# Layer-1 conv output gate: half-array projection into PSUM banks 6 and 7, and its sigmoid evacuation

A Trainium2 kernel in raw Bass, reviewed for correctness before it was run.

## The reference

~~~python
import numpy as np
import jax
import jax.numpy as jnp
def _softmax(x, axis=-1):
    return jax.nn.softmax(x, axis=axis)
def _gelu(x):
    return jax.nn.gelu(x, approximate=True)
def _silu(x):
    return jax.nn.silu(x)
def _sigmoid(x):
    return jax.nn.sigmoid(x)
def _layernorm(x, axis=-1, eps=1e-05):
    m = jnp.mean(x, axis=axis, keepdims=True)
    v = jnp.var(x, axis=axis, keepdims=True)
    return (x - m) / jnp.sqrt(v + eps)
def _scatter_add(tgt, idx, src, axis=0):
    return tgt.at[idx].add(src)
def _segment_sum(src, seg, n):
    return jax.ops.segment_sum(src, seg, n)
kernel_name = 'mk_metaformer_d2_conv_nhwc128_r4_13f1d5'
def setup_inputs(seed: int=0):
    np.random.seed(seed)
    _w = jnp.asarray
    def _rec_inputs():
        import jax
        import jax.numpy as jnp
        _gk = jax.random.key(seed)
        x = -0.000125 + 0.9999 * jax.random.normal(jax.random.fold_in(_gk, 1), (1, 128, 128, 32), jnp.float32)
        return x
    x = _rec_inputs()
    def _L0_conv_setup():
        import jax, jax.numpy as jnp
        import numpy as np
        EPS = 1e-05
        def _layernorm(x, w, b):
            mu = jnp.mean(x, axis=-1, keepdims=True)
            var = jnp.mean(jnp.square(x - mu), axis=-1, keepdims=True)
            return (x - mu) * jax.lax.rsqrt(var + EPS) * w + b
        key = jax.random.key(seed)
        ks = jax.random.split(key, 8)
        B, N, D = (1, 128, 32)
        x = jax.random.normal(ks[0], (B, N, N, D), dtype=jnp.float32)
        mask = jnp.round(jax.random.uniform(ks[1], (B, N, N), dtype=jnp.float32) * 0.6 + 0.4)
        ln1_w = jnp.ones((D,), jnp.float32)
        ln1_b = jnp.zeros((D,), jnp.float32)
        ln2_w = jnp.ones((D // 2,), jnp.float32)
        ln2_b = jnp.zeros((D // 2,), jnp.float32)
        sd = 1.0 / np.sqrt(D)
        pi_w = jax.random.normal(ks[2], (D, D), jnp.float32) * sd
        pi_b = jnp.zeros((D,), jnp.float32)
        gi_w = jax.random.normal(ks[3], (D, D), jnp.float32) * sd
        gi_b = jnp.ones((D,), jnp.float32)
        sd2 = 1.0 / np.sqrt(D // 2)
        po_w = jax.random.normal(ks[4], (D // 2, D), jnp.float32) * sd2
        po_b = jnp.zeros((D,), jnp.float32)
        go_w = jax.random.normal(ks[5], (D // 2, D), jnp.float32) * sd2
        go_b = jnp.ones((D,), jnp.float32)
        return {'x': x, 'mask': mask, 'ln1_w': ln1_w, 'ln1_b': ln1_b, 'pi_w': pi_w, 'pi_b': pi_b, 'gi_w': gi_w, 'gi_b': gi_b, 'ln2_w': ln2_w, 'ln2_b': ln2_b, 'po_w': po_w, 'po_b': po_b, 'go_w': go_w, 'go_b': go_b}
    _L0_conv_all = _L0_conv_setup()
    _L0_conv_in = {k: v for k, v in _L0_conv_all.items() if k in ('mask', 'ln1_w', 'ln1_b', 'pi_w', 'pi_b', 'gi_w', 'gi_b', 'ln2_w', 'ln2_b', 'po_w', 'po_b', 'go_w', 'go_b')}
    del _L0_conv_all
    def _L0_ffn_setup():
        import jax, jax.numpy as jnp
        import numpy as np
        BN_EPS = 1e-05
        key = jax.random.key(seed)
        k1, k2, k3 = jax.random.split(key, 3)
        B, T, I, H = (16, 512, 32, 32)
        x = jax.random.normal(k1, (B, T, I), dtype=jnp.float32)
        W = jax.random.normal(k2, (H, I), dtype=jnp.float32) * (1.0 / np.sqrt(I))
        V = jnp.linalg.qr(jax.random.normal(k3, (H, H), dtype=jnp.float32))[0]
        gamma = jnp.ones((H,), dtype=jnp.float32)
        beta = jnp.zeros((H,), dtype=jnp.float32)
        return {'x': x, 'W': W, 'V': V, 'gamma': gamma, 'beta': beta}
    _L0_ffn_all = _L0_ffn_setup()
    _L0_ffn_in = {k: v for k, v in _L0_ffn_all.items() if k in ('W', 'V', 'gamma', 'beta')}
    del _L0_ffn_all
    def _L1_conv_setup():
        import jax, jax.numpy as jnp
        import numpy as np
        EPS = 1e-05
        def _layer_norm(x, w, b):
            mu = jnp.mean(x, axis=-1, keepdims=True)
            var = jnp.var(x, axis=-1, keepdims=True)
            return (x - mu) * jax.lax.rsqrt(var + EPS) * w + b
        key = jax.random.key(seed)
        ks = jax.random.split(key, 8)
        B, N, CZ, CH = (1, 128, 32, 32)
        s = 0.02
        return {'z': jax.random.normal(ks[0], (B, N, N, CZ), dtype=jnp.float32), 'mask': jnp.ones((B, N, N), dtype=jnp.float32), 'ln_in_w': jnp.ones((CZ,), jnp.float32), 'ln_in_b': jnp.zeros((CZ,), jnp.float32), 'w_ap': jax.random.normal(ks[1], (CZ, CH), jnp.float32) * s, 'b_ap': jnp.zeros((CH,), jnp.float32), 'w_ag': jax.random.normal(ks[2], (CZ, CH), jnp.float32) * s, 'b_ag': jnp.ones((CH,), jnp.float32), 'w_bp': jax.random.normal(ks[3], (CZ, CH), jnp.float32) * s, 'b_bp': jnp.zeros((CH,), jnp.float32), 'w_bg': jax.random.normal(ks[4], (CZ, CH), jnp.float32) * s, 'b_bg': jnp.ones((CH,), jnp.float32), 'ln_out_w': jnp.ones((CH,), jnp.float32), 'ln_out_b': jnp.zeros((CH,), jnp.float32), 'w_z': jax.random.normal(ks[5], (CH, CZ), jnp.float32) * s, 'b_z': jnp.zeros((CZ,), jnp.float32), 'w_g': jax.random.normal(ks[6], (CZ, CZ), jnp.float32) * s, 'b_g': jnp.ones((CZ,), jnp.float32)}
    _L1_conv_all = _L1_conv_setup()
    _L1_conv_in = {k: v for k, v in _L1_conv_all.items() if k in ('mask', 'ln_in_w', 'ln_in_b', 'w_ap', 'b_ap', 'w_ag', 'b_ag', 'w_bp', 'b_bp', 'w_bg', 'b_bg', 'ln_out_w', 'ln_out_b', 'w_z', 'b_z', 'w_g', 'b_g')}
    del _L1_conv_all
    def _L1_ffn_setup():
        import jax, jax.numpy as jnp
        import numpy as np
        B, N, D, C, E, K = (8, 2048, 32, 32, 8, 2)
        key = jax.random.key(seed)
        k0, k1, k2 = jax.random.split(key, 3)
        x = jax.random.normal(k0, (B, N, D), dtype=jnp.float32)
        router_w = jax.random.normal(k1, (D, E), dtype=jnp.float32) * 0.05
        router_b = jnp.zeros((E,), dtype=jnp.float32)
        expert_w = jax.random.normal(k2, (E, D, C), dtype=jnp.float32) * (1.0 / np.sqrt(D))
        expert_b = jnp.zeros((E, C), dtype=jnp.float32)
        return {'x': x, 'router_w': router_w, 'router_b': router_b, 'expert_w': expert_w, 'expert_b': expert_b}
    _L1_ffn_all = _L1_ffn_setup()
    _L1_ffn_in = {k: v for k, v in _L1_ffn_all.items() if k in ('router_w', 'router_b', 'expert_w', 'expert_b')}
    del _L1_ffn_all
    return {'x': x, 'L0_conv_mask': _L0_conv_in['mask'], 'L0_conv_ln1_w': _L0_conv_in['ln1_w'], 'L0_conv_ln1_b': _L0_conv_in['ln1_b'], 'L0_conv_pi_w': _L0_conv_in['pi_w'], 'L0_conv_pi_b': _L0_conv_in['pi_b'], 'L0_conv_gi_w': _L0_conv_in['gi_w'], 'L0_conv_gi_b': _L0_conv_in['gi_b'], 'L0_conv_ln2_w': _L0_conv_in['ln2_w'], 'L0_conv_ln2_b': _L0_conv_in['ln2_b'], 'L0_conv_po_w': _L0_conv_in['po_w'], 'L0_conv_po_b': _L0_conv_in['po_b'], 'L0_conv_go_w': _L0_conv_in['go_w'], 'L0_conv_go_b': _L0_conv_in['go_b'], 'L0_ffn_W': _L0_ffn_in['W'], 'L0_ffn_V': _L0_ffn_in['V'], 'L0_ffn_gamma': _L0_ffn_in['gamma'], 'L0_ffn_beta': _L0_ffn_in['beta'], 'L1_conv_mask': _L1_conv_in['mask'], 'L1_conv_ln_in_w': _L1_conv_in['ln_in_w'], 'L1_conv_ln_in_b': _L1_conv_in['ln_in_b'], 'L1_conv_w_ap': _L1_conv_in['w_ap'], 'L1_conv_b_ap': _L1_conv_in['b_ap'], 'L1_conv_w_ag': _L1_conv_in['w_ag'], 'L1_conv_b_ag': _L1_conv_in['b_ag'], 'L1_conv_w_bp': _L1_conv_in['w_bp'], 'L1_conv_b_bp': _L1_conv_in['b_bp'], 'L1_conv_w_bg': _L1_conv_in['w_bg'], 'L1_conv_b_bg': _L1_conv_in['b_bg'], 'L1_conv_ln_out_w': _L1_conv_in['ln_out_w'], 'L1_conv_ln_out_b': _L1_conv_in['ln_out_b'], 'L1_conv_w_z': _L1_conv_in['w_z'], 'L1_conv_b_z': _L1_conv_in['b_z'], 'L1_conv_w_g': _L1_conv_in['w_g'], 'L1_conv_b_g': _L1_conv_in['b_g'], 'L1_ffn_router_w': _L1_ffn_in['router_w'], 'L1_ffn_router_b': _L1_ffn_in['router_b'], 'L1_ffn_expert_w': _L1_ffn_in['expert_w'], 'L1_ffn_expert_b': _L1_ffn_in['expert_b']}
def reference(x, L0_conv_mask, L0_conv_ln1_w, L0_conv_ln1_b, L0_conv_pi_w, L0_conv_pi_b, L0_conv_gi_w, L0_conv_gi_b, L0_conv_ln2_w, L0_conv_ln2_b, L0_conv_po_w, L0_conv_po_b, L0_conv_go_w, L0_conv_go_b, L0_ffn_W, L0_ffn_V, L0_ffn_gamma, L0_ffn_beta, L1_conv_mask, L1_conv_ln_in_w, L1_conv_ln_in_b, L1_conv_w_ap, L1_conv_b_ap, L1_conv_w_ag, L1_conv_b_ag, L1_conv_w_bp, L1_conv_b_bp, L1_conv_w_bg, L1_conv_b_bg, L1_conv_ln_out_w, L1_conv_ln_out_b, L1_conv_w_z, L1_conv_b_z, L1_conv_w_g, L1_conv_b_g, L1_ffn_router_w, L1_ffn_router_b, L1_ffn_expert_w, L1_ffn_expert_b):
    import jax
    import jax.numpy as jnp
    def _L0_conv_ref(x, mask, ln1_w, ln1_b, pi_w, pi_b, gi_w, gi_b, ln2_w, ln2_b, po_w, po_b, go_w, go_b):
        import jax, jax.numpy as jnp
        import numpy as np
        EPS = 1e-05
        def _layernorm(x, w, b):
            mu = jnp.mean(x, axis=-1, keepdims=True)
            var = jnp.mean(jnp.square(x - mu), axis=-1, keepdims=True)
            return (x - mu) * jax.lax.rsqrt(var + EPS) * w + b
        h = _layernorm(x, ln1_w, ln1_b)
        pi_out = h @ pi_w + pi_b
        gi_logits = h @ gi_w + gi_b
        g = pi_out * jax.nn.sigmoid(gi_logits) * mask[..., None]
        a1, b1, a2, b2 = jnp.split(g, 4, axis=-1)
        x1 = jnp.einsum('bikd,bjkd->bijd', a1, b1)
        x2 = jnp.einsum('bkid,bkjd->bijd', a2, b2)
        t = jnp.concatenate([x1, x2], axis=-1)
        t = _layernorm(t, ln2_w, ln2_b)
        po_out = t @ po_w + po_b
        go_logits = t @ go_w + go_b
        return po_out * jax.nn.sigmoid(go_logits) * mask[..., None]
    def _L0_ffn_ref(x, W, V, gamma, beta):
        import jax, jax.numpy as jnp
        import numpy as np
        BN_EPS = 1e-05
        B, T, H = (x.shape[0], x.shape[1], W.shape[0])
        Wx = jnp.einsum('bti,hi->bth', x, W)
        flat = Wx.reshape(B * T, H)
        mean = jnp.mean(flat, axis=0)
        var = jnp.var(flat, axis=0)
        Wx = ((flat - mean) * jax.lax.rsqrt(var + BN_EPS) * gamma + beta).reshape(B, T, H)
        Vt = V.T
        def step(yt, wx_t):
            yt = jax.nn.sigmoid(wx_t + yt @ Vt)
            return (yt, yt)
        y0 = jnp.zeros((B, H), dtype=Wx.dtype)
        _, ys = jax.lax.scan(step, y0, jnp.swapaxes(Wx, 0, 1))
        return jnp.swapaxes(ys, 0, 1)
    def _L1_conv_ref(z, mask, ln_in_w, ln_in_b, w_ap, b_ap, w_ag, b_ag, w_bp, b_bp, w_bg, b_bg, ln_out_w, ln_out_b, w_z, b_z, w_g, b_g):
        import jax, jax.numpy as jnp
        import numpy as np
        EPS = 1e-05
        def _layer_norm(x, w, b):
            mu = jnp.mean(x, axis=-1, keepdims=True)
            var = jnp.var(x, axis=-1, keepdims=True)
            return (x - mu) * jax.lax.rsqrt(var + EPS) * w + b
        m = mask[..., None]
        zn = _layer_norm(z, ln_in_w, ln_in_b)
        a = m * jax.nn.sigmoid(zn @ w_ag + b_ag) * (zn @ w_ap + b_ap)
        b = m * jax.nn.sigmoid(zn @ w_bg + b_bg) * (zn @ w_bp + b_bp)
        p = jnp.einsum('bikc,bjkc->bijc', a, b)
        x = _layer_norm(p, ln_out_w, ln_out_b) @ w_z + b_z
        g = jax.nn.sigmoid(zn @ w_g + b_g)
        return x * g
    def _L1_ffn_ref(x, router_w, router_b, expert_w, expert_b):
        import jax, jax.numpy as jnp
        import numpy as np
        B, N, D, C, E, K = (8, 2048, 32, 32, 8, 2)
        router_probs = jax.nn.softmax(x @ router_w + router_b, axis=-1)
        top_p, top_i = jax.lax.top_k(router_probs, K)
        top_p = top_p / jnp.sum(top_p, axis=-1, keepdims=True)
        expert_out = jnp.einsum('bnd,edc->bnec', x, expert_w) + expert_b
        gathered = jnp.take_along_axis(expert_out, top_i[..., None], axis=2)
        return jnp.einsum('bnk,bnkc->bnc', top_p, gathered)
    def _gn(v, G=32, eps=1e-05):
        B_, H_, W_, C_ = v.shape
        g = v.reshape(B_, H_, W_, G, C_ // G)
        m = jnp.mean(g, axis=(1, 2, 4), keepdims=True)
        s = jnp.var(g, axis=(1, 2, 4), keepdims=True)
        return ((g - m) / jnp.sqrt(s + eps)).reshape(v.shape)
    def _ln_c(v, eps=1e-06):
        m = jnp.mean(v, axis=-1, keepdims=True)
        s = jnp.var(v, axis=-1, keepdims=True)
        return (v - m) / jnp.sqrt(s + eps)
    def _ln_t(v, eps=1e-05):
        m = jnp.mean(v, axis=-1, keepdims=True)
        s = jnp.var(v, axis=-1, keepdims=True)
        return (v - m) / jnp.sqrt(s + eps)
    def _to_tokens(v):
        B_, H_, W_, C_ = v.shape
        return v.reshape(B_, H_ * W_, C_)
    def _from_tokens(t, like):
        return t.reshape(like.shape)
    x = x + _L0_conv_ref(_ln_c(x), L0_conv_mask, L0_conv_ln1_w, L0_conv_ln1_b, L0_conv_pi_w, L0_conv_pi_b, L0_conv_gi_w, L0_conv_gi_b, L0_conv_ln2_w, L0_conv_ln2_b, L0_conv_po_w, L0_conv_po_b, L0_conv_go_w, L0_conv_go_b)
    t = _to_tokens(x)
    t = t + _L0_ffn_ref(_ln_t(t), L0_ffn_W, L0_ffn_V, L0_ffn_gamma, L0_ffn_beta)
    x = _from_tokens(t, x)
    x = x + _L1_conv_ref(_ln_c(x), L1_conv_mask, L1_conv_ln_in_w, L1_conv_ln_in_b, L1_conv_w_ap, L1_conv_b_ap, L1_conv_w_ag, L1_conv_b_ag, L1_conv_w_bp, L1_conv_b_bp, L1_conv_w_bg, L1_conv_b_bg, L1_conv_ln_out_w, L1_conv_ln_out_b, L1_conv_w_z, L1_conv_b_z, L1_conv_w_g, L1_conv_b_g)
    t = _to_tokens(x)
    t = t + _L1_ffn_ref(_ln_t(t), L1_ffn_router_w, L1_ffn_router_b, L1_ffn_expert_w, L1_ffn_expert_b)
    x = _from_tokens(t, x)
    return x
_drawn_inputs = setup_inputs
def setup_inputs(seed=0):
    import zlib
    import numpy as np
    out = dict(_drawn_inputs(seed))
    spreads = {'L0_conv_ln1_w': (1.0, 0.2),
     'L0_conv_ln1_b': (0.0, 0.1),
     'L0_conv_pi_b': (0.0, 0.1),
     'L0_conv_gi_b': (1.0, 0.2),
     'L0_conv_ln2_w': (1.0, 0.2),
     'L0_conv_ln2_b': (0.0, 0.1),
     'L0_conv_po_b': (0.0, 0.1),
     'L0_conv_go_b': (1.0, 0.2),
     'L0_ffn_gamma': (1.0, 0.2),
     'L0_ffn_beta': (0.0, 0.1),
     'L1_conv_ln_in_w': (1.0, 0.6),
     'L1_conv_ln_in_b': (0.0, 0.1),
     'L1_conv_b_ap': (0.0, 0.1),
     'L1_conv_b_ag': (1.0, 0.6),
     'L1_conv_b_bp': (0.0, 0.1),
     'L1_conv_b_bg': (1.0, 0.6),
     'L1_conv_ln_out_w': (1.0, 0.2),
     'L1_conv_ln_out_b': (0.0, 0.1),
     'L1_conv_b_z': (0.0, 0.1),
     'L1_conv_b_g': (1.0, 0.6),
     'L1_ffn_router_b': (0.0, 0.1),
     'L1_ffn_expert_b': (0.0, 0.1)}
    factors = {'L1_conv_w_ag': 4.686, 'L1_conv_w_bg': 5.508, 'L1_conv_w_g': 3.034}
    for name, (base, spread) in spreads.items():
        noise = np.random.default_rng([zlib.crc32(name.encode()), seed]).standard_normal(out[name].shape)
        drawn = base * np.exp(spread * noise) if base else spread * noise
        out[name] = jnp.asarray(drawn.astype(out[name].dtype))
    for name, factor in factors.items():
        out[name] = (out[name] * factor).astype(out[name].dtype)
    return out
~~~

## The kernel before

This version passed the check below.

Parts that the change does not touch are left out, as marked.

~~~python
from contextlib import ExitStack
import concourse.bass as bass
from concourse import mybir
ALU = mybir.AluOpType
ACT = mybir.ActivationFunctionType
AX = mybir.AxisListType
F32 = mybir.dt.float32
BF16 = mybir.dt.bfloat16
I32 = mybir.dt.int32
P = 128
C = 32
D2 = C // 2
S = P // C
TILES = P // S
HALF = P // 2
GROUP = 4
GROUPS = TILES // GROUP
BANK = 512
EXPERTS = 8
CHUNK = 16
NCHUNKS = P * P // CHUNK
FIRST = 4
SWEPT = CHUNK - FIRST
EPS_LN = 1e-5
EPS_C = 1e-6
STEPS = 14
PICKED = 2
LOGIT_BANKS = (2, 3, 6, 7)
FOUND = ((0, 2), (0, 3), (1, 2), (2, 2), (3, 2), (1, 3), (2, 3), (3, 3))
RANKED = ((0, 2), (1, 2), (0, 3), (2, 2), (1, 3), (2, 3))
K3 = 3 * S * EXPERTS
Z_BANKS = (6, 7, 2, 3, 4, 5)
PAIRS = (0, 4, 6)
LOWEST = -3.0e38
SAME = 2.0 ** -22
ROOT = float(0x5F3759DF)
CUBIC = 0.375
RAW = {"A": (0, 64), "C": (64, 192), "G": (192, 224), "Z": (224, 256), "R": (256, 264),
       "W": (264, 296), "V": (296, 328), "gamma": (328, 329), "beta": (329, 330)}
NRAW = 330
RAW_O = (264, 328)
NROW = 328
LN_OF = {"A": 0, "C": 1, "G": 1, "Z": 2, "R": None}
def build(nc, a, out):
    ctx = ExitStack()
    with ctx:
        def sb(name, shape, dt=F32):
            return ctx.enter_context(nc.sbuf_tensor(name, shape, dt))
        def sem(name):
            return ctx.enter_context(nc.semaphore(name))
# ... lines 51 to 151 left out
        ps = ctx.enter_context(nc.psum_tensor("ps", [P, 8 * BANK], F32))
# ... lines 153 to 250 left out
        QUARTERS = 4
        QT = P // QUARTERS
        HALVES = 2
        HT = P // HALVES
# ... lines 255 to 425 left out
        def x2_q(q):
            return x2[:, :, :].rearrange("p (s q t) c -> p q s t c", q=QUARTERS, t=GROUP)[:, q, :, :, :]
        def in_parts(t, st, q):
            v = t.rearrange("p (S h q t) n -> p h q S t n", S=S, h=2, t=GROUP)
            return v[:, st, bass.ds(q, 1), :, :, :].rearrange("p a S t n -> p (a S) t n")
# ... lines 431 to 573 left out
        def _(sp):
# ... lines 575 to 607 left out
            sp.wait_ge(stored, 16 * GROUPS)
        def split_rows(eng, chained, lo, hi):
            c = slice(lo, hi)
            chained(eng, eng.tensor_copy(b_hi[:, c], b_full[:, c]))
# ... lines 612 to 627 left out
        def _(pool):
# ... lines 629 to 661 left out
            def mask_gated(pj, msk, chans, per):
                def f(g, s, early):
# ... lines 664 to 666 left out
                    for h in range(per):
# ... lines 668 to 670 left out
                        v = v[:, bass.ds(per * g + h, 1), :, :].rearrange("p a o k -> p (a o) k")
                        pool.tensor_tensor(v, v, m.to_broadcast([P, chans, n]), ALU.mult).then_inc(pj.masked, 1)
                return f
            def ln_weights(lo, hi, n):
                pool.tensor_copy(lhs_b[0:C, n, :], lnv[:, 2 * n + 1:2 * n + 2].to_broadcast([C, P]))
                pool.tensor_tensor(raw_s[:, lo:hi], raw[0:C, lo:hi],
# ... lines 677 to 683 left out
            then(pool, pool.tensor_scalar(w_mean[:, 0:1], w_mean[:, 0:1], -1.0 / C, None, ALU.mult))
            pool.tensor_tensor(raw_s[:, 264:296], raw[0:C, 264:296], w_mean[:, 0:1].to_broadcast([C, C]), ALU.add)
            pool.tensor_copy(raw_s[:, 256:264], raw[0:C, 256:264])
            pool.tensor_copy(raw_s[:, 296:NRAW], raw[0:C, 296:NRAW])
            pool.tensor_copy(lhs_b[0:D2, 3, :], lnv[0:D2, 7:8].to_broadcast([D2, P]))
            pool.tensor_tensor(raw_os[:, :], raw_o[0:D2, :], lnv[0:D2, 6:7].to_broadcast([D2, 2 * C]), ALU.mult)
            ln_weights(64, 224, 1)
            ln_weights(224, 256, 2)
# ... lines 692 to 721 left out
            for h in range(2):
                block_diag(pool, w_c[:, h, :, :], rep_w[:, 64 + 64 * h:128 + 64 * h], blk4, S, 2 * C)
            block_diag(pool, w_g[:, :, :], rep_w[:, 192:224], blk4, S, C)
            block_diag(pool, w_z[:, :, :], rep_w[:, 224:256], blk4, S, C)
            block_diag(pool, w_r[:, :, :], rep_w[:, 256:264], blk4, S, EXPERTS)
            pool.drain().then_inc(rest_built, 1)
            then(pool, pool.tensor_scalar(mid128[:, :].rearrange("p (s c) -> p s c", s=S),
                                          blk4[:, :].unsqueeze(2).to_broadcast([P, S, C]), -1.0 / C, None, ALU.mult))
            pool.tensor_tensor(mid128[:, :], mid128[:, :], ident[:, :], ALU.add).then_inc(mid_built, 1)
            then(pool, pool.tensor_copy(ident_b[:, :], ident[:, :]))
            for k in range(3):
                rs = slice(C * k, C * k + C)
                then(pool, pool.tensor_copy(pick[rs, :, :, :].rearrange("p s h (e d) -> p (s h e) d", d=C),
                                            ident[rs, rs].unsqueeze(2).to_broadcast([C, C, C])))
            then(pool, pool.tensor_tensor(slot8[:, :], eighth[:, 0:S], eighth[:, S:2 * S], ALU.add))
            then(pool, pool.tensor_tensor(slot8[:, :], slot8[:, :], eighth[:, 2 * S:3 * S], ALU.add))
# ... lines 738 to 743 left out
            for k in range(3):
                pool.tensor_tensor(e_bias[0:K3, k, :, :], e_part[0:K3, k, :].unsqueeze(1).to_broadcast([K3, S, C]),
                                   slot8[0:K3, :].unsqueeze(2).to_broadcast([K3, S, C]), ALU.mult)
            pool.drain().then_inc(e_built, 1)
            pool.wait_ge(ld_mc, 16)
# ... lines 749 to 765 left out
            def gate_bias(g):
                v = out_gate[:, 16 * g:16 * g + 16, :]
                b = b_full[:, RAW["Z"][0]:RAW["Z"][1]].unsqueeze(1).to_broadcast([P, 16, C])
                t = xn[:, g % 2, :, :].rearrange("p a b -> p (a b)").rearrange("p (t c) -> p t c", c=C)
                pool.tensor_tensor(t, v, b, ALU.mult).then_inc(z_bias, 1)
# ... lines 771 to 775 left out
            pool.wait_ge(p_c.turned, GROUPS)
            pool.wait_ge(gate_kept, GROUPS)
            gate_bias(0)
            for g in range(GROUPS):
# ... lines 780 to 786 left out
            def scale_d(p):
                pool.wait_ge(n_d.done, p + 1)
                lo, hi = n_d.pieces[p]
                for g in range(lo // 16, hi // 16):
                    scale_group(pool, p_d, C, x2_flat)(g, g % 2, g < 2)
            for p in range(len(n_d.pieces)):
                scale_d(p)
            def eight(q):
                return slice(8 * q, 8 * q + 8)
            def tiles(t, q):
                return t[:, QT * EXPERTS * q:QT * EXPERTS * (q + 1)].rearrange("p (u n) -> p u n", u=8)
# ... lines 798 to 810 left out
            def each(m, q):
                return bcast(quarter(red[:, m, :], q), EXPERTS)
            ranks = rank[:, :].unsqueeze(1).to_broadcast([P, QT, EXPERTS])
            def ranked(dst, t, m, q):
                then(pool, pool.tensor_tensor(of(t, q), of(t, q), each(m, q), ALU.subtract))
# ... lines 816 to 853 left out
        def sweep_pe(pe, stepped, state, base, first=False, begun=None, after=None):
            def summed(st, k, b):
                return bank(2 + 2 * st + b)[:, 0:P]
            def step(k, b):
                for st in range(2):
                    pe.matmul(summed(st, k, b), w_bs[:, :], flat(x_cm, CHUNK * st + k), start=True,
                              stop=False, skip_group_check=True)
                for st in range(2):
                    pe.wait_ge(state[st], base + k)
                    pe.matmul(summed(st, k, b), v_t[:, :], flat(y_cm, CHUNK * st + k - 1), start=False,
                              stop=True, skip_group_check=True).then_inc(stepped[st], 1)
            begin = FIRST + 1 if first else 1
            if not first:
                last = y_cm[:, 2 * CHUNK - 1, :]
                for st in range(2):
                    pe.matmul(summed(st, 0, 0), w_bs[:, :], x_cm[:, CHUNK * st, :], start=True, stop=False,
                              skip_group_check=True)
                if begun:
                    begun()
                pe.matmul(summed(0, 0, 0), v_next[:, :], last, start=False, stop=False, skip_group_check=True)
                pe.matmul(summed(0, 0, 0)[:, 1:P], v_wrap[:, :], last[:, 0:P - 1], start=False, stop=True,
                          skip_group_check=True).then_inc(stepped[0], 1)
                pe.matmul(summed(1, 0, 0), v_t[:, :], y_cm[:, CHUNK - 1, :], start=False, stop=True,
                          skip_group_check=True).then_inc(stepped[1], 1)
            if after:
                for k in range(1, CHUNK):
# ... lines 880 to 887 left out
        def sweep_act(act, stepped, state, base, first=0, kept=None, looped=False):
            def step(k, b):
                for st in range(2):
                    act.wait_ge(stepped[st], base + k + 1)
                    act.activation(flat(y_cm, k + CHUNK * st), bank(2 + 2 * st + b)[:, 0:P],
                                   ACT.Sigmoid, bias=bn[:, 9:10]).then_inc(state[st], 1)
            if looped:
                with act.Fori(0, CHUNK // 2) as it:
# ... lines 896 to 906 left out
        def _(pe):
            def repeat(dst, src, lhs, signal=None):
                ins = pe.matmul(dst, lhs, src, start=True, stop=True, skip_group_check=True)
                if signal:
                    ins.then_inc(signal, 1)
# ... lines 912 to 917 left out
            def idle_products(b, n):
                for _ in range(n):
                    pe.matmul(bank(b).rearrange("p (k o) -> p k o", o=P), ones_h[:, :],
                              ones_b[:, :].unsqueeze(1).to_broadcast([P, GROUP, P]), start=True, stop=True,
                              skip_group_check=True)
            def bias_into(b, key, start=True):
                lo, hi = RAW[key]
                r = rows[:, lo:hi]
                n = hi - lo
                k = BANK // n
                pe.matmul(b.rearrange("p (k o) -> p k o", k=k), ones_h[:, :],
                          r.unsqueeze(1).to_broadcast([P, k, n]), start=True, stop=False,
                          skip_group_check=True)
            def bias_halves(banks, key):
                lo, hi = RAW_O if key == "O" else RAW[key]
                n = hi - lo
                for r in range(2):
                    rs = slice(HALF * r, HALF * r + HALF)
                    w = n // 2
                    k = BANK // n
                    v = rows[rs, lo:hi].rearrange("p (h o) -> p h o", h=2).unsqueeze(2)
                    v = v.to_broadcast([HALF, 2, k, w])
                    d = banks[r].rearrange("p (h s o) -> p h s o", h=2, s=k)
                    pe.matmul(d, ones_b[rs, :], v, start=True, stop=False, skip_group_check=True)
            def project_a(g, s, early):
                pe.wait_ge(p_a.copied, g + 1)
# ... lines 944 to 946 left out
                for t in range(GROUP):
                    for r in range(2):
                        rs = slice(HALF * r, HALF * r + HALF)
                        d = bank(2 + 2 * s + r).rearrange("p (h t n) -> p h t n", h=2, t=GROUP)[:, :, t, :]
                        ins = pe.matmul(d, xt[rs, s, t, :],
                                        w_a[rs, :, 2 * r:2 * r + 2, :].rearrange("p h s c -> p h (s c)"),
                                        start=False, stop=(t == GROUP - 1), skip_group_check=True)
                ins.then_inc(p_a.projected, 1)
            pe.wait_ge(rows_built, 1)
# ... lines 956 to 962 left out
            for key in ("C", "G", "Z", "R"):
                lo, hi = RAW[key]
                ln = LN_OF[key]
                repeat(bank(0)[:, lo - 64:hi - 64], raw[:, lo:hi], lhs_b[:, 4 if ln is None else ln, :],
                       w_repeated if key == "R" else None)
            idle_products(1, 5)
# ... lines 969 to 975 left out
            for d in range(8):
                b = bank(6 + d // 4)
                ins = pe.matmul(b[:, (d % 4) * P:(d % 4 + 1) * P], gated[:, 16 + d, :], gated[:, 24 + d, :],
                                start=True, stop=True, skip_group_check=True)
            ins.then_inc(e_prod, 1)
            pe.wait_ge(e_copy_a, 2)
            pe.wait_ge(e_copy_v, 2)
            for d in range(8):
                b = bank(4 + d // 4)
                ins = pe.matmul(b[:, (d % 4) * P:(d % 4 + 1) * P], gated_t[:, d, :], gated_t[:, 8 + d, :],
                                start=True, stop=True, skip_group_check=True)
            ins.then_inc(e_prod, 1)
            pe.wait_ge(o_built, 1)
            def project_o(g, s, early):
# ... lines 990 to 996 left out
                for t in range(2):
                    for r in range(2):
                        rs = slice(HALF * r, HALF * r + HALF)
                        d = bank(2 + 2 * s + r).rearrange("p (h t n) -> p h t n", h=2, t=2)[:, :, t, :]
                        ins = pe.matmul(d, xt[rs, s, t, :],
                                        w_o[rs, :, S * r:S * r + S, :].rearrange("p h s c -> p h (s c)"),
                                        start=False, stop=(t == 1), skip_group_check=True)
                ins.then_inc(p_o.projected, 1)
            pe.wait_ge(n_o.summing, 1)
# ... lines 1006 to 1023 left out
            for st in range(2):
                pe.matmul(bank(2 + 2 * st)[:, 0:P], w_bt[:, :], x_cm[:, CHUNK * st + FIRST, :], start=True,
                          stop=True, skip_group_check=True).then_inc(s_step[st], 1)
            idle_products(1, 3)
            pe.wait_ge(bn_dve, 1)
# ... lines 1029 to 1039 left out
                    pe.wait_ge(s_state[st], SWEPT)
            sweep_pe(pe, s_step, s_state, -FIRST, True)
            def turn_y(q, st):
                to = bank(6 * (q % 2) + st).rearrange("p (S t c) -> p t S c", S=S, c=C)
                for t in range(GROUP):
                    ins = pe.transpose(to[:, t, :, :], y_cm[:, CHUNK * st + GROUP * q + t, :], ident[:, :])
                return ins
            def turn_quarter(q):
                if q >= 2:
                    pe.wait_ge(y_added, q - 1)
                turn_y(q, 0)
                turn_y(q, 1).then_inc(y_turn, 1)
            sweep_pe(pe, s_step, s_state, SWEPT, begun=first_swept,
                     after={GROUP * (q + 1): lambda q=q: turn_quarter(q) for q in range(QUARTERS - 1)})
            for st in range(2):
                pe.wait_ge(s_state[st], SWEPT + CHUNK)
            pe.wait_ge(y_added, QUARTERS - 2)
            turn_y(QUARTERS - 1, 0)
            pe.wait_ge(ends_kept, 2)
            pe.transpose(bank(2)[0:1, 0:P], dmax[:, :], ident[:, :]).then_inc(flag_turned, 1)
            turn_y(QUARTERS - 1, 1).then_inc(y_turn, 1)
            idle_products(3, 5)
            pe.wait_ge(flag_set, 1)
            again = pe.value_load(flag_i[0:1, 0:1], min_val=0, max_val=1)
            with pe.If(again > 0):
                with pe.Fori(0, NCHUNKS - 1) as n:
                    pe.wait_ge(ends_again, n + 1)
                    sweep_pe(pe, r_step, r_state, n * CHUNK)
                for st in range(2):
                    pe.wait_ge(r_state[st], (NCHUNKS - 1) * CHUNK)
                pe.wait_ge(y_added, QUARTERS)
                with pe.Fori(0, QUARTERS) as q:
                    pe.wait_ge(again_staged, q + 1)
                    for st in range(2):
                        to = bank(st).rearrange("p (S t c) -> p t S c", S=S, c=C)
                        for t in range(GROUP):
                            ins = pe.transpose(to[:, t, :, :], xt[:, st, t, :], ident[:, :])
                    ins.then_inc(y_again, 1)
                pe.wait_ge(again_scaled, 2)
            pe.wait_ge(rest_built, 1)
            pe.wait_ge(y_added, QUARTERS - 1)
            def project_c(g, s, early):
                pe.wait_ge(p_c.copied, g + 1)
                if g == 0:
                    pe.wait_ge(y_added, QUARTERS)
                bias_into(bank(6 + s), "G")
                gv = bank(6 + s).rearrange("p (h r t n) -> p h t r n", h=2, r=2, t=2)
                for t in range(GROUP):
                    ins = pe.matmul(gv[:, t // 2, t % 2, :, :], xt[:, s, t, :],
                                    w_g[:, :, :].rearrange("p (r s) c -> p r (s c)", r=2), start=False,
                                    stop=(t == 3), skip_group_check=True)
                ins.then_inc(gate_ready, 1)
                for h in range(2):
                    if not (early and s == 0):
                        pe.wait_ge(p_c.used, 2 * g + h - 1)
                    bias_halves((bank(2 + 2 * h), bank(3 + 2 * h)), "C")
                    for t in range(2):
                        for r in range(2):
                            rs = slice(HALF * r, HALF * r + HALF)
                            d = bank(2 + 2 * h + r).rearrange("p (h t n) -> p h t n", h=2, t=2)[:, :, t, :]
                            ins = pe.matmul(d, xt[rs, s, 2 * h + t, :],
                                            w_c[rs, :, 2 * r:2 * r + 2, :].rearrange("p h s c -> p h (s c)"),
                                            start=False, stop=(t == 1), skip_group_check=True)
                    ins.then_inc(halves, 1)
            groups_held(pe, turn_group(pe, p_c), project_c)
            pe.wait_ge(gate_kept, GROUPS - 1)
            pe.wait_ge(p_c.masked, 1)
            pe.transpose(bank(6)[:, 0:P], mask_e[:, :], ident[:, :]).then_inc(mask_turned, 1)
            idle_products(0, 10)
            pe.wait_ge(p_c.masked, 2 * GROUPS)
            def c_products(q):
                b = bank(4 + q % 2)
                pe.wait_ge(f_copy_a, q + 1)
                pe.wait_ge(f_copy_v, q + 1)
                if q >= 2:
                    pe.wait_ge(f_kept, q - 1)
                for t in range(4):
                    ins = pe.matmul(b[:, t * P:(t + 1) * P], gated_t[:, 4 * q + t, :],
                                    gated_t[:, C + 4 * q + t, :], start=True, stop=True, skip_group_check=True)
                ins.then_inc(f_prod, 1)
            for q in range(8):
                if q >= 2:
                    pe.wait_ge(f_copy_a, q - 1)
                    pe.wait_ge(f_copy_v, q - 1)
                for t in range(4):
                    pe.transpose(bank(q % 2)[:, t * P:(t + 1) * P], gated[:, 4 * q + t, :], ident[:, :])
                for t in range(4):
                    ins = pe.transpose(bank(2 + q % 2)[:, t * P:(t + 1) * P], gated[:, C + 4 * q + t, :],
                                       ident[:, :])
                ins.then_inc(f_turn, 1)
                if q:
                    c_products(q - 1)
            c_products(7)
            def turn_z(g):
                if g >= 2:
                    pe.wait_ge(p_z.copied, g - 1)
# ... lines 1136 to 1139 left out
            def project_z(g):
# ... lines 1141 to 1144 left out
                for t in range(GROUP):
                    ins = pe.matmul(bank(Z_BANKS[g % slots])[:, t * P:(t + 1) * P], xt[:, g % 2, t, :],
                                    w_z[:, :, :].rearrange("p s c -> p (s c)"), start=True, stop=True,
                                    skip_group_check=True)
                ins.then_inc(p_z.projected, 1)
            pe.wait_ge(gate_kept, GROUPS)
            pe.wait_ge(f_kept, 8)
            turn_z(0)
# ... lines 1153 to 1158 left out
            def bias_r(q):
                lo, hi = RAW["R"]
                pe.matmul(bank(LOGIT_BANKS[q])[:, 0:QT * EXPERTS].rearrange("p (k o) -> p k o", o=EXPERTS),
                          ones_h[:, :], rows[:, lo:hi].unsqueeze(1).to_broadcast([P, QT, EXPERTS]), start=True,
                          stop=False, skip_group_check=True)
            for q in range(QUARTERS):
                bias_r(q)
            def router(g):
                pe.wait_ge(p_d.copied, g + 1)
                for t in range(GROUP):
# ... lines 1169 to 1171 left out
                    ins = pe.matmul(bank(LOGIT_BANKS[u // 8])[:, at:at + n], xd[:, u, :],
                                    w_r[:, :, :].rearrange("p s e -> p (s e)"), start=False, stop=True,
                                    skip_group_check=True)
                if g % 2 == 1:
                    ins.then_inc(d_logits, 1)
# ... lines 1177 to 1186 left out
            def spread_w(G, s):
# ... lines 1188 to 1196 left out
                for h in range(2):
                    ins = pe.matmul(bank(PAIRS[u % 3] + h), pick[0:K3, s, h, :],
                                    w_t[:, GROUP * P * G:GROUP * P * (G + 1)], start=True, stop=True,
                                    skip_group_check=True)
                ins.then_inc(w_spread, 1)
            def bias_e(G):
# ... lines 1203 to 1207 left out
                for k in range(3):
                    pe.matmul(bank(2), e_bias[0:K3, k, :, :].rearrange("p s c -> p (s c)"),
                              w_t[:, GROUP * P * G:GROUP * P * (G + 1)], start=(k == 0), stop=False,
                              skip_group_check=True)
            def project_e(G):
                pe.wait_ge(weighed, 4 * G + 4)
                for h in range(2):
                    for s in range(S):
                        ins = pe.matmul(bank(2)[C * s:C * s + C, :], w_xm[:, h, :],
                                        xw(4 * G + s)[:, h, :], start=False, stop=(h == 1), skip_group_check=True)
                ins.then_inc(p_d.projected, 1)
            def turn_back(G):
# ... lines 1220 to 1229 left out
            pe.matmul(bank(4)[:, 0:2 * C], mid128[:, :], w_x[:, :, :].rearrange("p h c -> p (h c)"), start=True,
                      stop=True, skip_group_check=True).then_inc(x_mid, 1)
            for g in range(GROUPS):
                turn(g, g % 2, g < 2)
# ... lines 1234 to 1253 left out
        def _(act):
            for dst, src in weights_a()[:3]:
                act.dma_start(dst, src).then_inc(ld_a, 16)
            def gates_a(g, s, early):
# ... lines 1258 to 1261 left out
                act.activation(sg[:, s, :].rearrange("p (r n) -> p r n", r=2), v,
                               ACT.Sigmoid).then_inc(p_a.gates, 1)
            def gates_o(g, s, early):
                act.wait_ge(p_o.projected, g + 1)
# ... lines 1266 to 1268 left out
                act.activation(sg[:, s, :].rearrange("p (t r n) -> p r t n", t=2, r=2), v,
                               ACT.Sigmoid).then_inc(p_o.gates, 1)
            def x_loaded(p):
                act.wait_ge(ld_x[p], 16)
# ... lines 1273 to 1293 left out
                act.wait_ge(p_o.added, 2 * (q + 1))
            fused_act(act, n_o, pair_t, pair_ready, copy_group(act, p_o, 2), gates_o,
                      after={5: lambda: take_square(act, n_b, x, 0, x_summed),
                             7: lambda: take_square(act, n_b, x, 1, x_summed)})
            def keep_wv():
                act.wait_ge(wv_turned, 1)
                act.activation(w_bt[:, :], bank(6)[:, 0:P], ACT.Copy)
                act.activation(v_t[:, :], bank(6)[:, P:2 * P], ACT.Copy)
                act.activation(v_next[:, C:P], bank(6)[:, P:2 * P - C], ACT.Copy)
                act.activation(v_wrap[P - C:P, 0:C], bank(6)[P - C:P, 2 * P - C:2 * P],
                               ACT.Copy).then_inc(wv_kept, 1)
            for q in range(2, QUARTERS):
                take_square(act, n_b, x, q, x_summed)
            keep_wv()
            def copy_b(g, s, early):
                act.wait_ge(p_b.turned, g + 1)
                v = x_cm.rearrange("p (g t) i -> p g (t i)", t=GROUP)[:, bass.ds(g, 1), :]
                act.activation(v.rearrange("p a n -> p (a n)"), bank(s), ACT.Copy).then_inc(p_b.copied, 1)
            groups_straight(act, copy_b, nothing)
            act.wait_ge(bn_done, 1)
            for st in range(2):
                act.wait_ge(s_step[st], 1)
                act.activation(y_cm[:, CHUNK * st + FIRST, :], bank(2 + 2 * st)[:, 0:P], ACT.Sigmoid,
                               bias=bn[:, 9:10], scale=bn[:, 8:9]).then_inc(s_state[st], 1)
            sweep_act(act, s_step, s_state, -FIRST, FIRST + 1)
            sweep_act(act, s_step, s_state, SWEPT, kept=lambda: act.wait_ge(ends_kept, 1))
            def square_late(q):
                act.wait_ge(y_added, q + 1)
                o, v = square_of(q)
                act.activation(o, v, ACT.Square).then_inc(c_squared, 1)
            square_late(2)
            act.wait_ge(flag_set, 1)
            again = act.value_load(flag_i[0:1, 0:1], min_val=0, max_val=1)
            with act.If(again > 0):
                with act.Fori(0, NCHUNKS - 1) as n:
                    act.wait_ge(ends_again, n + 1)
                    sweep_act(act, r_step, r_state, n * CHUNK, looped=True)
            def copy_c(g, s, early):
                act.wait_ge(p_c.turned, g + 1)
                if not early:
                    act.wait_ge(halves, 2 * g - 2)
                act.activation(xt[:, s, :, :].rearrange("p a b -> p (a b)"), bank(s),
                               ACT.Copy).then_inc(p_c.copied, 1)
            def gates_c(g, s, early):
                act.wait_ge(gate_ready, g + 1)
                v = in_parts(out_gate, s, g // 2).rearrange("p S t c -> p S (t c)")
                act.activation(v, bank(6 + s).rearrange("p (S n) -> p S n", S=S), ACT.Sigmoid)\
                   .then_inc(gate_kept, 1)
                for h in range(2):
                    act.wait_ge(halves, 2 * g + h + 1)
                    if not (early and s == 0):
                        act.wait_ge(p_c.used, 2 * g + h - 1)
                    v = bank(2 + 2 * h, 2).rearrange("p (r h n) -> p r h n", h=2, n=2 * P)[:, :, 0, :]
                    act.activation(sg[:, h, :].rearrange("p (r n) -> p r n", n=2 * P), v,
                                   ACT.Sigmoid).then_inc(p_c.gates, 1)
            groups_held_copies(act, copy_c, gates_c, begun=lambda: square_late(3))
            act.wait_ge(mask_turned, 1)
            act.activation(mask_t[:, :], bank(6)[:, 0:P], ACT.Copy).then_inc(mask_kept, 1)
            def keep(q):
                act.wait_ge(f_prod, q + 1)
                act.activation(prod_t[:, :, 4 * q:4 * q + 4],
                               bank(4 + q % 2).rearrange("p (c j) -> p j c", j=P), ACT.Copy).then_inc(f_kept, 1)
            def square_pair(n):
                act.wait_ge(f_kept, 2 * n + 2)
                v = squares[:, :].rearrange("p (j c) -> p j c", c=C)
                act.activation(v[:, :, 8 * n:8 * n + 8], prod_t[:, :, 8 * n:8 * n + 8],
                               ACT.Square).then_inc(f_squared, 1)
            for q in range(8):
                act.wait_ge(f_turn, q + 1)
                act.activation(gated_t[:, 4 * q:4 * q + 4, :].rearrange("p a b -> p (a b)"), bank(q % 2),
                               ACT.Copy).then_inc(f_copy_a, 1)
                if q:
                    keep(q - 1)
                if q in (2, 4, 6):
                    square_pair(q // 2 - 1)
            keep(7)
            square_pair(3)
            def z_summed(p):
                act.wait_ge(p_z.added, 2 * (p + 1))
            for g in range(GROUPS):
                copy_group(act, p_z)(g, g % 2, g < 2)
            for q in range(2):
                take_square(act, n_d, x2, q, z_summed)
            def copy_d(g, s, early):
                act.wait_ge(p_d.turned, g + 1)
                v = xd.rearrange("p (g t) i -> p g (t i)", t=GROUP)[:, bass.ds(g, 1), :]
                act.activation(v.rearrange("p a n -> p (a n)"), bank(s), ACT.Copy).then_inc(p_d.copied, 1)
            def weigh_pair(q):
                if q < PICKED:
                    act.wait_ge(chosen, STEPS * q + 7)
                else:
                    act.wait_ge(most_found, found_at(q, 2))
                act.activation(quarter(red[:, 4, :], q), quarter(red[:, 2, :], q), ACT.Sigmoid)
                act.activation(quarter(red[:, 5, :], q), quarter(red[:, 2, :], q), ACT.Sigmoid,
                               scale=-1.0).then_inc(d_second, 1)
            def keep_logits(q):
# ... lines 1390 to 1392 left out
            def cast_weights(q, k):
                part = slice(QT * EXPERTS * q, QT * EXPERTS * (q + 1))
                if k:
                    act.wait_ge(w_left, cast_at(q, 0))
# ... lines 1397 to 1453 left out
        def _(dve):
            dve.memset(ones_b[:, :], 1.0)
            dve.memset(ones_h[HALF:P, :], 0.0)
            dve.memset(v_next[:, :], 0.0)
            dve.memset(v_wrap[:, :], 0.0)
            dve.memset(lhs_b[0:C, 4, :], 0.0)
            dve.memset(lhs_b[C:C + 1, :, :], 1.0)
            dve.memset(ones_h[0:HALF, :], 1.0)
            chain(dve, dve.memset(lhs_b[0:D2 + 1, 3, :], 1.0))
            def ln_weights(lo, hi, n):
                dve.tensor_copy(lhs_b[0:C, n, :], lnv[:, 2 * n + 1:2 * n + 2].to_broadcast([C, P]))
                return dve.tensor_scalar(raw_s[:, lo:hi], raw[0:C, lo:hi], lnv[:, 2 * n:2 * n + 1], None,
                                         ALU.mult)
            def x_ready(p):
# ... lines 1468 to 1519 left out
            def scale_b(g, s, early):
# ... lines 1521 to 1526 left out
                dve.tensor_tensor(xn[:, s, :, :].rearrange("p t (s c) -> p s t c", s=S), src,
                                  r.unsqueeze(3).to_broadcast([P, S, GROUP, C]), ALU.mult)\
                   .then_inc(p_b.scaled, 1)
            def stats_b(g, s, early):
# ... lines 1531 to 1590 left out
            with dve.If(again > 0):
# ... lines 1592 to 1599 left out
                with dve.Fori(0, QUARTERS) as q:
                    v = y_cm.rearrange("p (h q t) i -> p q h (t i)", h=2, t=GROUP)[:, bass.ds(q, 1), :, :]
                    dve.tensor_copy(xt[:, :, :, :].rearrange("p h t i -> p h (t i)"),
                                    v.rearrange("p a h n -> p (a h) n")).then_inc(again_staged, 1)
                    add_y(q, 0, y_again, again_added)
# ... lines 1605 to 1650 left out
            for q in range(8):
                dve.wait_ge(f_turn, q + 1)
                dve.tensor_tensor(gated_t[:, C + 4 * q:C + 4 * q + 4, :],
                                  bank(2 + q % 2).rearrange("p (a b) -> p a b", b=P),
                                  mask_t[:, :].unsqueeze(1).to_broadcast([P, 4, P]), ALU.mult).then_inc(f_copy_v, 1)
                if q in (2, 4, 6):
                    part_sum(q // 2 - 1)
# ... lines 1658 to 1664 left out
            def scale_gate(m):
                v = out_gate[:, 32 * m:32 * m + 32, :]
                dve.tensor_tensor(v, v, bcast(rstd[:, 32 * m:32 * m + 32], C), ALU.mult).then_inc(z_gate, 1)
            def gate_z(g):
                dve.wait_ge(z_gate, g // 2 + 1)
                dve.wait_ge(p_z.projected, g + 1)
                if g >= 2:
                    dve.wait_ge(p_z.added, g - 1)
                v = out_gate[:, 16 * g:16 * g + 16, :].rearrange("p t c -> p (t c)")
                dve.tensor_tensor(sg[:, g % 2, :], bank(Z_BANKS[g % len(Z_BANKS)]), v,
                                  ALU.mult).then_inc(p_z.used, 1)
# ... lines 1676 to 1693 left out
            def choose(q, n):
# ... lines 1695 to 1700 left out
                logits = bank(LOGIT_BANKS[q])[:, 0:QT * EXPERTS].rearrange("p (j e) -> p j e", e=EXPERTS)
                ranks = rank[:, :].unsqueeze(1).to_broadcast([P, QT, EXPERTS])
                if n == 0:
                    dve.wait_ge(d_logits, q + 1)
# ... lines 1705 to 1737 left out
            def weigh(u):
# ... lines 1739 to 1742 left out
                dve.tensor_tensor(xw(u), bank(PAIRS[u % 3], 2).rearrange("p (h n) -> p h n", h=2),
                                  xr(u).unsqueeze(1).to_broadcast([P, 2, BANK]), ALU.mult).then_inc(weighed, 1)
            def add_experts(G):
                dve.wait_ge(q_turned, G + 1)
# ... lines 1747 to 1769 left out
_INS = ["x", "L0_conv_mask", "L0_conv_ln1_w", "L0_conv_ln1_b", "L0_conv_pi_w", "L0_conv_pi_b", "L0_conv_gi_w",
# ... lines 1771 to 1776 left out
def kernel(**inputs):
# ... lines 1778 to 1783 left out
    for name in _INS:
        v = _np.ascontiguousarray(inputs[name])
        arrays[f"in_{name}_dram"] = v
        args[name] = nc.dram_tensor(f"in_{name}_dram", v.shape, _mybir.dt.from_np(v.dtype),
                                    kind="ExternalInput").ap()
    out = nc.dram_tensor("out_0_dram", (1, P, P, C), _mybir.dt.float32, kind="ExternalOutput").ap()
# ... lines 1790 to 1793 left out
~~~

## The change

The gate projection in `project_c` multiplied all 128 contraction rows by a block-diagonal weight, half of which is zero for any given pair of slots. The change splits it into two 64-row products per tile. Slots 0–1 go to bank 6 and slots 2–3 to bank 7, so the two row tiles of the array can run side by side, as the A, O and C projections already do. The sigmoid in `gates_c` then reads both half-filled banks in one instruction, and a new wait on `gate_kept` protects the banks, which every group now uses.

~~~diff
--- before.py
+++ after.py
@@ -1081,14 +1081,22 @@
             def project_c(g, s, early):
                 pe.wait_ge(p_c.copied, g + 1)
                 if g == 0:
                     pe.wait_ge(y_added, QUARTERS)
-                bias_into(bank(6 + s), "G")
-                gv = bank(6 + s).rearrange("p (h r t n) -> p h t r n", h=2, r=2, t=2)
+                if g:
+                    pe.wait_ge(gate_kept, g)
+                lo, hi = RAW["G"]
+                for r in range(2):
+                    rs = slice(HALF * r, HALF * r + HALF)
+                    pe.matmul(bank(6 + r)[:, 0:2 * P].rearrange("p (k o) -> p k o", o=C), ones_b[rs, :],
+                              rows[rs, lo:hi].unsqueeze(1).to_broadcast([HALF, 2 * GROUP, C]), start=True,
+                              stop=False, skip_group_check=True)
                 for t in range(GROUP):
-                    ins = pe.matmul(gv[:, t // 2, t % 2, :, :], xt[:, s, t, :],
-                                    w_g[:, :, :].rearrange("p (r s) c -> p r (s c)", r=2), start=False,
-                                    stop=(t == 3), skip_group_check=True)
+                    for r in range(2):
+                        rs = slice(HALF * r, HALF * r + HALF)
+                        ins = pe.matmul(bank(6 + r)[:, HALF * t:HALF * t + HALF], xt[rs, s, t, :],
+                                        w_g[rs, 2 * r:2 * r + 2, :].rearrange("p s c -> p (s c)"), start=False,
+                                        stop=(t == GROUP - 1), skip_group_check=True)
                 ins.then_inc(gate_ready, 1)
                 for h in range(2):
                     if not (early and s == 0):
                         pe.wait_ge(p_c.used, 2 * g + h - 1)
@@ -1335,11 +1343,11 @@
                 act.activation(xt[:, s, :, :].rearrange("p a b -> p (a b)"), bank(s),
                                ACT.Copy).then_inc(p_c.copied, 1)
             def gates_c(g, s, early):
                 act.wait_ge(gate_ready, g + 1)
-                v = in_parts(out_gate, s, g // 2).rearrange("p S t c -> p S (t c)")
-                act.activation(v, bank(6 + s).rearrange("p (S n) -> p S n", S=S), ACT.Sigmoid)\
-                   .then_inc(gate_kept, 1)
+                v = in_parts(out_gate, s, g // 2).rearrange("p (h r) t c -> p r h (t c)", r=2)
+                act.activation(v, bank(6, 2).rearrange("p (r a h n) -> p r a h n", r=2, a=2, h=2)[:, :, 0, :, :],
+                               ACT.Sigmoid).then_inc(gate_kept, 1)
                 for h in range(2):
                     act.wait_ge(halves, 2 * g + h + 1)
                     if not (early and s == 0):
                         act.wait_ge(p_c.used, 2 * g + h - 1)
~~~

## The check

The check is the build for the chip, then a run in the instruction-level simulator with its race detector on. The run must end, and the outputs must be finite and agree with the reference within bounds. The ways it can end:

A. it passes
B. a data race: two accesses to the same memory (SBUF, PSUM or DRAM) that nothing orders, a PSUM bank conflict among them
C. a semaphore race: a wait that different increments can meet, or an increment or clear that is not ordered with a wait and can change what the wait sees
D. deadlock or hang: instructions wait on each other for ever, whether the build finds the cycle, the simulator stops, or the run times out
E. NaN or inf turns up in an output or on the way
F. wrong values: finite, but they differ from the reference by more than the check allows
G. a read of memory that was never written or still holds another tile's data, or an access out of bounds
H. the build refuses the kernel: no space, an operand or instruction that the hardware rules do not allow, or a check of the builder such as low-precision accumulation
I. the chip stops the program with an error

## The review, before the run

**Layout.** Before, tile t and slot 2r+s landed at column 256·(t//2) + 128·r + 64·(t%2) + 32·s + c. The sigmoid read this as S' = 2·(t//2) + r, with 128 columns for each S'.
- Now bank 6+r holds column 64·t + 32·s + c, which equals 128·h + 64·(t%2) + 32·s + c with h = t//2.
- The source view `"p (r a h n) -> p r a h n"` at a = 0 gives [P, r, h, 128]. The destination `"p (h r) t c -> p r h (t c)"` gives S' = 2h + r.
- The two agree, and (t c) merges because t has stride C.

**Weights.** `w_g[rs, 2 * r:2 * r + 2, :]` is the non-zero block for rows 64r to 64r+63. Nothing is lost.

**Bias.** `ones_b[rs, :]` against `rows[rs, lo:hi]` is the form `bias_halves` already uses. `ones_h` is zero on the upper half, which implies that each half of `rows` sums to the bias. The code that builds `rows` is not shown, so column range "G" rests on that inference. The shape is 8 × 32 = 256 columns, matching `[:, 0:2 * P]`.

**Accumulation flags.** Each bank gets one `start=True` bias product, then four accumulating products on disjoint columns already covered by the bias. The two row halves write different banks. The PSUM page of the Trainium skill reports that two row tiles writing one bank and quadrant collide, and this arrangement avoids that.

**Entry to banks 6 and 7.** `turn_y(3, …)` wrote both. Group 0 waits `y_added >= QUARTERS` before its bias, so both are free.

**Group to group.** `if g: pe.wait_ge(gate_kept, g)` makes group g wait for the sigmoid of group g−1. `gate_kept` rises once per group, on ACT only, so the count is exact.
- No new cycle appears. The gate sigmoid of group g−1 needs only `gate_ready >= g`, from `project_c(g-1)`.
- `project_c(g)` already depended on `gates_c(g-1)` through `p_c.used >= 2g-1`.

**Completion signal.** `gate_ready` sits on the last product (t = 3, r = 1). PE products finish in order, so bank 6 is complete as well.

**Exit from banks 6 and 7 (least trusted).** After the groups, PE runs unchanged code:

`pe.wait_ge(gate_kept, GROUPS - 1)`
`pe.wait_ge(p_c.masked, 1)`
`pe.transpose(bank(6)[:, 0:P], mask_e[:, :], ident[:, :])`

GROUPS is 8, so the wait is for 7, which covers the sigmoids of groups 0 to 6. That was exact under `bank(6 + s)`: the last user of bank 6 was group 6, and group 7 sat in bank 7. Now group 7 fills bank 6 too, and its sigmoid reads columns 0–255 of bank 6. The transpose overwrites columns 0–127 of that bank.

The other possible orderings do not close this:
- In `project_c(7)` the last wait is `p_c.used >= 2*7+1-1 = 14`. That covers groups 0–6 only and so implies `gates_c(6)`, not `gates_c(7)`.
- `p_c.masked >= 1` concerns an early half.
- `p_c.masked >= 2 * GROUPS` would imply `gates_c(7)`, but PE waits for it only after the transpose and `idle_products(0, 10)`.
- PE waits for `gate_kept >= GROUPS` only before `turn_z(0)`.

The eighth sigmoid's read and the transpose's write of bank 6 are therefore unordered. In time, PE still has the C products of group 7 to run, so the sigmoid may usually win and the values may come out right. A detector that follows semaphores would still report the pair. The PSUM page of the Trainium skill also says that a TensorE write against a ScalarE read on one bank and quadrant is a collision that the hardware does not arbitrate.

**Later users.** ACT's mask copy from bank 6 follows `mask_turned` in program order. `Z_BANKS` come after `gate_kept >= GROUPS` and `f_kept >= 8`. Both are safe.

Chances: A 6%, B 86%, C 1%, D 2%, E 1%, F 2%, G 1%, H 1%, I 0%.

Forecast: B

## The result

The version failed with a data race.

~~~text
PsumBankConflict: PSUM bank conflict (core 0): PE WRITE(ps) and the earlier Activation READ(ps) both use PSUM bank 6, partitions 0-31, and nothing orders them: the earlier instruction is Activation instruction #154 and engine PE is only synchronized with Activation instructions through #153. Two engines may not access one 2048-byte PSUM bank within the same 32-partition quadrant at the same time, reads included and whether or not their bytes overlap (here partitions 0-127 on Activation and 0-127 on PE): the bank is one single-ported RAM per partition and the hardware does not arbitrate. On trn2 the NEFF runs to completion and NRT reports TRAINIUM_NC_ERROR_TYPE_PSUM_COLLISION (NRT_EXEC_COMPLETED_WITH_ERR, code 1004), a colliding read can return corrupted data and a colliding Activation or DVE write is mostly dropped; measured for every pairing of a PE write, an Activation read or write and a DVE read or write in one block, clean across quadrants and across banks. Order the two with a semaphore wait, or put them on different banks. (neuron-cc's scheduler fences such pairs, in a pass concourse does not run; Tile serializes the accesses to each PSUM bank.)
Prior Instruction I-2732 : ACT Activation wait:S[gate_ready]>=8 out=[dt.float32@out_gate_set+896:[[4096, 128], [1024, 2], [2048, 2], [1, 128]]] in=[dt.float32@ps_set+3072:[[4096, 128], [512, 2], [1, 256]], 0, 1, 0] func=ActivationFunctionType.Sigmoid  update:S[gate_kept]++1
Current Instruction I-1689 :  PE Matmult wait:S[pc_masked]>=1 out=[dt.float32@ps_set+3072:[[4096, 128], [1, 128]]] in=[dt.float32@ident_set:[[128, 128], [1, 128]], dt.float32@mask_e_set:[[128, 128], [1, 128]]] start_tensor_calc=True stop_tensor_calc=True is_transpose=True tile_size=(128, 128) tile_position=(0, 0)  update:S[mask_turned]++1
~~~

## The repair

A later version passed the same check. Against the failing version:

~~~diff
--- before.py
+++ after.py
@@ -1104,19 +1104,19 @@
                     for t in range(2):
                         for r in range(2):
                             rs = slice(HALF * r, HALF * r + HALF)
                             d = bank(2 + 2 * h + r).rearrange("p (h t n) -> p h t n", h=2, t=2)[:, :, t, :]
                             ins = pe.matmul(d, xt[rs, s, 2 * h + t, :],
                                             w_c[rs, :, 2 * r:2 * r + 2, :].rearrange("p h s c -> p h (s c)"),
                                             start=False, stop=(t == 1), skip_group_check=True)
                     ins.then_inc(halves, 1)
             groups_held(pe, turn_group(pe, p_c), project_c)
-            pe.wait_ge(gate_kept, GROUPS - 1)
+            pe.wait_ge(gate_kept, GROUPS)
             pe.wait_ge(p_c.masked, 1)
             pe.transpose(bank(6)[:, 0:P], mask_e[:, :], ident[:, :]).then_inc(mask_turned, 1)
             idle_products(0, 10)
             pe.wait_ge(p_c.masked, 2 * GROUPS)
             def c_products(q):
                 b = bank(4 + q % 2)
                 pe.wait_ge(f_copy_a, q + 1)
                 pe.wait_ge(f_copy_v, q + 1)
                 if q >= 2:
~~~

## Why

**The fault.** The change divided the gate products between PSUM banks 6 and 7 in another way, but a wait further down still counted for the old placement.

The old code wrote all of group g's gate products to `bank(6 + s)`. With s = g % 2, bank 6 held groups 0, 2, 4 and 6, and bank 7 held groups 1, 3, 5 and 7. The new code writes `bank(6 + r)` for r = 0 and 1, so every group fills both banks. The new sigmoid reads both through `bank(6, 2)`.

After the last group, PE runs these unchanged lines:

`pe.wait_ge(gate_kept, GROUPS - 1)`
`pe.wait_ge(p_c.masked, 1)`
`pe.transpose(bank(6)[:, 0:P], mask_e[:, :], ident[:, :])`

GROUPS is TILES // GROUP = 32 // 4 = 8, so the first wait asks for 7. Each `gates_c` raises `gate_kept` once, so 7 means that the sigmoids of groups 0 to 6 are done. In the old layout group 6 was the last user of bank 6, and 7 was enough. In the new layout group 7 is the last user, and its sigmoid raises the count to 8.

**How the message comes about.**
- The Activation waits for `gate_ready` >= 8, and the code waits for g + 1, so g = 7.
- Its output offset of 896 agrees. With st = 1 and q = 3, `in_parts` gives (16 + 12) · 32 = 896.
- Its input starts at 3072 = 6 · 512, the start of bank 6, and takes 256 columns from each of two banks.
- The PE instruction is the transpose that raises `mask_turned`, writing 128 columns from 3072.

The bytes therefore overlap, although sharing a bank and quadrant would have been enough.

No other wait joins the two. The last wait in `project_c(7)` is `p_c.used` >= 14, which covers the halves of groups 0 to 6. `p_c.masked` >= 1 is met by a single half. PE's waits for `2 * GROUPS` on `p_c.masked` and for `GROUPS` on `gate_kept` come after the transpose. The tool found PE ordered through Activation instruction #153, while the sigmoid is #154.

**The repair.** One line changes: `pe.wait_ge(gate_kept, GROUPS)`. The increment hangs on the sigmoid itself, so a count of 8 means that its read of bank 6 is complete before PE writes there. This is the missing order, so it cures the fault and does not merely silence the detector.

It adds no circular wait. In PE's order `project_c(7)` comes first and raises `gate_ready` to 8, and PE reaches the wait afterwards. The eighth sigmoid needs that count and nothing from the transpose. The repaired version ran to its end.

**What has nothing to do with it.** The repair leaves the split products, the `ones_b` bias products, the new view in `gates_c` and the new `if g:` wait as they were, and that version passed. The layout, bias and accumulation of the change are therefore sound within the check. The later `pe.wait_ge(gate_kept, GROUPS)` before `turn_z(0)` still stands, but it came too late to protect this transpose.

**What is not settled.** The run stopped at the conflict, so it does not show whether the failing version's values would have been right. It does not show how close in time the two accesses come. The listing does not show which instruction #153 is.

## On a chip

It can do harm on a chip: the PSUM page of the Trainium skill says that a TensorE write and a ScalarE read of one bank and quadrant at the same time are not arbitrated, raise `PSUM_COLLISION` (status 1004) and mostly give the reader wrong data. If the sigmoid ran wholly after the transpose, it would read transposed mask values in place of gate sums in columns 0 to 127 of bank 6, which follows from the code. Whether the two would meet in time on a chip is not shown; PE still has the last group's C products to run first, so the sigmoid may often finish before the transpose.

## The review in hindsight

The review named the pair of accesses and the right letter. The deciding step was to follow banks 6 and 7 past the end of the edited function and ask whom the old wait had covered: "That was exact under `bank(6 + s)`: the last user of bank 6 was group 6, and group 7 sat in bank 7."

It then counted the other waits that could have closed the gap. It showed that `p_c.used` >= 14 stops at group 6 and that the two sufficient waits come after the transpose. That ruled out an indirect order instead of assuming there was none.

One smaller step was loose. The review says that `ones_h` being zero on the upper half "implies that each half of `rows` sums to the bias". The memsets set `ones_h` to 1 on partitions 0–63 and to 0 on 64–127, so it speaks only for the first half of `rows`. The support for the second half is `bias_halves`, which uses `ones_b[rs, :]` on both halves, though not for key "G" in the lines shown. The review marked the point as an inference, and the repaired version passed with that code unchanged.

## What to carry to other kernels

When a change replaces buffers alternated by parity with buffers that every trip uses, recount every later wait whose number relied on the parity, including waits outside the edited functions. A wait for N − 1 of N trips does not cover the last trip, so check which bank that trip uses and, if it is the same one, what else orders it. For each PSUM bank, find the last reader under the new layout and check that the next writer's wait covers that read, directly or by implication, and does not stop at a count that an earlier trip can meet.
